# A change to a kernel

A Trainium2 kernel in raw Bass. Each change is traced through the code before it is run; then its result is given, and at the end why.

## The inputs

The reference program's inputs, by name, type and shape:

~~~text
x: float32 [1250, 768]
src: int32 [40000]
dst: int32 [40000]
L0_gnn_W1: float32 [768, 1024]
L0_gnn_a_src1: float32 [4, 256]
L0_gnn_a_dst1: float32 [4, 256]
L0_gnn_b1: float32 [1024]
L0_gnn_g1: float32 [1024]
L0_gnn_be1: float32 [1024]
L0_gnn_Wr1: float32 [768, 1024]
L0_gnn_br1: float32 [1024]
L0_gnn_W2: float32 [1024, 768]
L0_gnn_a_src2: float32 [1, 768]
L0_gnn_a_dst2: float32 [1, 768]
L0_gnn_b2: float32 [768]
L0_gnn_g2: float32 [768]
L0_gnn_be2: float32 [768]
L0_gnn_Wr2: float32 [1024, 768]
L0_gnn_br2: float32 [768]
L0_ffn_W1: float32 [8, 768, 384]
L0_ffn_b1: float32 [8, 384]
L0_ffn_W2: float32 [8, 384, 768]
L0_ffn_b2: float32 [8, 768]
L0_ffn_Wr: float32 [768, 8]
L0_ffn_br: float32 [8]
~~~

## The kernel

This version passes the check below. Parts that the changes do not touch are left out, as marked.

~~~python
from contextlib import ExitStack
import numpy as np
import concourse.bass as bass
from concourse import mybir
F32 = mybir.dt.float32
BF16 = mybir.dt.bfloat16
I32 = mybir.dt.int32
U32 = mybir.dt.uint32
I16 = mybir.dt.int16
U16 = mybir.dt.uint16
ALU = mybir.AluOpType
ACT = mybir.ActivationFunctionType
AX = mybir.AxisListType.X
ds = bass.ds
N, D = 1250, 768
TP, NT = 125, 10
H, HC = 4, 256
C1 = H * HC
NE = 40000
EG, CG, EK = 80, 4, 125
NCH = EG * CG
GC = 8
WD, NW = 25, 50
# ... lines 24 to 31 stand in the diff
KF = FI // 128
CAP = 1280
XR = D + 1 + E
NONE = 1 << 20
NEG = -1.0e30
# ... lines 37 to 40 left out
XW = HC + 1
# ... lines 42 to 45 left out
PASSES = 2 * H
EBUF = 4
# ... lines 48 to 51 left out
PAIR = ((0, 1), (2, 4), (5, 6))
# ... lines 53 to 55 left out
        self.eng, self.sem, self.base, self.n = eng, sem, 0, 0
    def link(self, ins):
        self.n += 1
        ins.then_inc(self.sem, 1)
        self.eng.wait_ge(self.sem, self.base + self.n)
# ... lines 61 to 67 left out
def gnn_ffn(nc, x, src, dst, W1, a_src1, a_dst1, b1, g1, be1, Wr1, br1, W2, a_src2, a_dst2, b2, g2, be2, Wr2,
            br2, F1, fb1, F2, fb2, Fr, fbr, out):
    res1_d = nc.dram_tensor("res1_d", (NT, TP, C1), F32, kind="Internal").ap()
    xr_d = nc.dram_tensor("xr_d", (NT, TP, D), F32, kind="Internal").ap()
    adm_d = nc.dram_tensor("adm_d", (2, H, NT, TP), F32, kind="Internal").ap()
    xs_d = nc.dram_tensor("xs_d", (E * CAP, XR), F32, kind="Internal").ap()
    out_t = out.rearrange("(t p) d -> t p d", p=TP)
    with ExitStack() as ctx:
        def region(name, words):
            return ctx.enter_context(nc.sbuf_tensor(name, [128, words], F32))
# ... lines 78 to 90 stand in the diff
                v = reg[0:rows, at[0]:at[0] + words]
                at[0] += words
                assert at[0] <= reg.shape[1], (at[0], reg.shape)
                return v
            return take
        def r3(v, a):
            return v.rearrange("p (a b) -> p a b", a=a)
        k = carver(RK)
        ident = k(128)
        upper = k(TP, TP)
        identb = k(63).bitcast(BF16)[0:TP, 0:TP]
        negib = k(63).bitcast(BF16)[0:TP, 0:TP]
# ... lines 103 to 109 stand in the diff
        rstd = k(1, TP)
        mhalf = k(1, TP)
        pause = k(1, TP)
        mx = r3(k(H * NT, TP), H)
        tneg = r3(k(H * NT, TP), H)
        negm = r3(k(H * NT, TP), H)
        adm = k(2 * H * NT, TP).rearrange("p (q h t) -> p q h t", q=2, h=H)
        rden = r3(k(NT * H, TP), NT)
# ... lines 118 to 135 left out
        nm2 = k(2, TP)
        gsum = k(2, TP)
        gex = r3(k(2 * 8, TP), 2)
        lgk = r3(k(2 * 8, TP), 2)
        tok = k(NT, TP).bitcast(I32)
# ... lines 141 to 148 stand in the diff
        xn = [RB[0:TP, i * D:(i + 1) * D] for i in range(2)]
        jnk = r3(RB[:, 2 * D:3 * D], 3)
        zrow = RB[:, 3 * D:3 * D + XR]
        a = carver(RW2)
        ohk = a(OB * GC * NT * WD // 2, TP).bitcast(BF16).rearrange("p (s c q) -> p s c q", s=OB, c=GC)
        ohq = a(OB * GC * TP // 2, TP).bitcast(BF16).rearrange("p (s w) -> p s w", s=OB)
        qT = a(NCH + 16, TP)
        keyT = a(NCH + 16, TP)
        winb = a(NT * WD // 2, TP).bitcast(I16)
        iq = a(63, TP).bitcast(BF16)[:, 0:TP]
        zb = a(NT * PW // 2, TP).bitcast(BF16)
        jmax1 = a(N, TP)
        tab_i = a(NW, 1).bitcast(I32)
        tab_f = r3(a(4 * NW, 1), 4)
        gmm = a(2 * CG, EG)
# ... lines 164 to 171 stand in the diff
        e_i = r3(c(2 * CG * EK, EG).bitcast(I32), 2)
        e_f = r3(c(2 * CG * EK, EG), 2)
        e_b = c(CG * EK, EG)
        e_q = c(CG * EK, EG)
        as_bc = r3(RW1[0:TP, 0:H * N], H)
        lmt = RW1[0:TP, H * N:H * N + N // 2].bitcast(BF16).rearrange("p (m d) -> p m d", m=NT)
        jmax = [RB[0:TP, 0:N], jmax1]
        rst = RB[0:TP, N:N + C1]
        admT = RW1[0:2 * H * NT, H * N + N // 2:H * N + N // 2 + TP]
        rrow = [RW2[0:TP, 0:2 * N]] + [RX[0:TP, i * 2 * N:(i + 1) * 2 * N] for i in range(3)]
        ering = RW2[0:TP, K1 * D:K1 * D + EBUF * N].rearrange("p (s q d) -> p s q d", s=EBUF, q=2)
        hb = RW1[0:TP, 0:NT * H * XW].rearrange("p (t h c) -> p t h c", t=NT, h=H)
        bia = r3(RB[0:TP, 0:3 * C1], 3)
        w2s = r3(RW2[:, 0:K1 * D], K1)
        wr2s = r3(RW2[:, K1 * D:2 * K1 * D], K1)
        off2 = RW1[0:TP, 2 * KD * C1 - D:2 * KD * C1]
        s0 = NT * 2 * DW
        hn = [RW1[0:TP, NT * H * XW:NT * H * XW + C1], RXL[0:TP, s0:s0 + C1]]
        stg = [RXL[0:TP, s0 + C1 + i * D:s0 + C1 + (i + 1) * D] for i in range(2)]
        xl2 = RXL[0:TP, 0:s0].rearrange("p (t c w) -> p t c w", t=NT, c=2)
        c = carver(RX)
        rsb = c(C1, TP)
        br1_bc = c(C1, TP)
        h1T_1, h1T_0, h1T_2 = (r3(c(K1 * TP), K1) for _ in range(3))
# ... lines 196 to 198 left out
        lmt2 = RW1[0:TP, 4 * N:5 * N].bitcast(BF16).rearrange("p (s m d) -> p s m d", s=2, m=NT)
        jas2 = RW1[0:TP, 0:4 * D].rearrange("p (s m c w) -> p s m c w", s=2, m=2, c=2)
        jmax2 = r3(RW1[0:TP, 2 * N:4 * N], 2)
        c = carver(RX)
        r2row = c(2 * N, TP)
        p2 = [RW1[0:TP, m * N:(m + 1) * N] for m in range(NT - 1)] + [c(N, TP)]
# ... lines 205 to 210 left out
        WE = KD * FI + KF * D
        WRING = 4
        wbuf = RW2X[:, 0:WRING * WE]
        d = carver(RXL[:, s0:NT * H * XW])
# ... lines 215 to 219 left out
        n_f = d(8, 1)
# ... lines 221 to 229 left out
        xfT = r3(d(KD * TP), KD)
        hb2.append(d(D, TP))
        f = carver(RW1)
        xs = f(XR)
        xsT = r3(f(KD * 128), KD)
# ... lines 235 to 248 left out
        PSA = ctx.enter_context(nc.psum_tensor("PSA", [128, 8 * 512], F32))
        ps = [PSA[:, i * 512:(i + 1) * 512] for i in range(8)]
        ld_x0 = sem("ld_x0")
        ld_x1 = sem("ld_x1")
        ld_x = sem("ld_x")
# ... lines 254 to 260 stand in the diff
        consts = sem("consts")
        dve_own = sem("dve_own")
        pool_own = sem("pool_own")
        edges_ready = sem("edges_ready")
# ... lines 265 to 267 left out
        table_ready = sem("table_ready")
        wa1_step = sem("wa1_step")
        wa1_ready = sem("wa1_ready")
        var_ready = sem("var_ready")
        rstd_ready = sem("rstd_ready")
        xn_ready = sem("xn_ready")
        xt_turned = sem("xt_turned")
        xt_ready = sem("xt_ready")
        dense_done = sem("dense_done")
# ... lines 277 to 284 stand in the diff
        hist_kept = sem("hist_kept")
        res1_stored = sem("res1_stored")
        ones_ready = sem("ones_ready")
        asb_done = sem("asb_done")
# ... lines 289 to 298 left out
        rrow_loaded = [sem(f"rrow_loaded{h}") for h in range(H)]
# ... lines 300 to 375 left out
        def step_wait(eng, i):
            p, m = divmod(i, NT)
# ... lines 378 to 381 left out
        def rows(eng, o, i, s):
            eng.dma_start(o[0:112], i[0:112]).then_inc(s, 16)
            eng.dma_start(o[112:TP], i[112:TP]).then_inc(s, 16)
        @block.sync
        def _(sp):
            x_t = x.rearrange("(t p) d -> t p d", p=TP)
            rows(sp, xall[:, 0, :], x_t[0], ld_x0)
# ... lines 389 to 410 stand in the diff
            sp.wait_ge(admT_ready, 1)
            sp.dma_start(adm_d.rearrange("q h t d -> (q h t) d"), admT).then_inc(adm_stored, 16)
            sp.wait_ge(adm_stored, 16)
            for h in range(1, H):
# ... lines 415 to 424 left out
            for m, w in enumerate((b1, g1, be1)):
                sp.dma_start(bia[:, m, :], w[None, :].to_broadcast([TP, C1])).then_inc(ld_bias, 16)
            sp.wait_ge(tile_done, HT * 6)
            sp.dma_start(br1_bc, br1[None, :].to_broadcast([TP, C1])).then_inc(ld_br1, 16)
            rows(sp, rsb, res1_d[0], res_loaded)
            sp.wait_ge(h1_ready, 1)
            rows(sp, rsb, res1_d[1], res_loaded)
# ... lines 432 to 435 left out
            for m in range(2):
                if m == 1:
                    sp.wait_ge(h1_ready, 2)
                    rows(sp, rsb, res1_d[2], res_loaded)
                sp.dma_start(wr2s[:, :, m * D2:(m + 1) * D2],
                             Wr2[:, m * D2:(m + 1) * D2].rearrange("(k p) c -> p k c", p=128)).then_inc(ld_wr2[m], 16)
            def store_xr(t):
                sp.wait_ge(xr_ready, t + 1)
                rows(sp, xr_d[t], stg[t % 2], xr_stored[t % 2])
            def load_x(t):
                rows(sp, xin, x_t[t], x_loaded)
            for t in range(NT):
                if t >= 2:
                    sp.wait_ge(h1_ready, t + 1)
                if 2 <= t < NT - 1:
                    rows(sp, rsb, res1_d[t + 1], res_loaded)
# ... lines 452 to 463 left out
            def load_expert(e):
                w0 = (e % WRING) * WE
                sp.dma_start(wbuf[:, w0:w0 + KD * FI].rearrange("p (k f) -> p k f", k=KD),
                             F1[e].rearrange("(k p) f -> p k f", p=128)).then_inc(w_in[e], 16)
                sp.dma_start(wbuf[:, w0 + KD * FI:w0 + WE].rearrange("p (k f) -> p k f", k=KF),
                             F2[e].rearrange("(k p) f -> p k f", p=128)).then_inc(w_in[e], 16)
            def load_xr(t):
                rows(sp, xr[t % 2], xr_d[t], xr_loaded[t % 2])
# ... lines 472 to 479 left out
            for t in range(NT):
# ... lines 481 to 485 left out
                rows(sp, out_t[t], xr[t % 2], x1_stored[t % 2])
# ... lines 487 to 490 left out
            for e in range(2):
                sp.wait_ge(w_in[e], 32)
                sp.sem_inc(w_ready, 1)
# ... lines 494 to 498 left out
            for e in range(2, E):
# ... lines 500 to 504 left out
                sp.sem_inc(w_ready, 1)
# ... lines 506 to 508 left out
        def _(pool):
# ... lines 510 to 519 left out
            own.link(g.iota(iscr[0:NW, 0:2 * NCH], pattern=[[-999, 2], [1, CG], [CG, EG]], base=1000, channel_multiplier=0))
            own.link(g.tensor_copy(gi.rearrange("p a b -> p (a b)"), iscr[0:NW, 0:2 * NCH]))
            own.link(g.iota(iscr[0:NW, 0:2], pattern=[[WD, 2]], base=0, channel_multiplier=WD))
            g.tensor_copy(wlo, iscr[0:NW, 0:1])
            own.link(g.tensor_copy(wsc, iscr[0:NW, 1:2]))
# ... lines 525 to 528 left out
            g.memset(qT[:, NCH:NCH + 16], 0.0)
            g.memset(tab_f, 0.0)
            g.memset(keyT[:, NCH:NCH + 16], -5000.0).then_inc(tabs_ready, 1)
# ... lines 532 to 544 left out
            g.memset(acum, 0.0).then_inc(consts, 1)
# ... lines 546 to 551 left out
            pool.wait_ge(wa1_ready, 1)
            g.memset(xl[:, :, :, HC:XW], 1.0).then_inc(ones_ready, 1)
# ... lines 554 to 622 left out
        def _(dve):
            v = nc.vector
            own = Chain(dve, dve_own)
            def norm_stats(t):
                if t >= 2:
                    dve.wait_ge(rstd_ready, t)
                for m in range(2):
                    own.link(v.bn_stats(bst[:, m, :], xall[:, t, m * (D // 2):(m + 1) * (D // 2)]))
                v.memset(pause, 0.0)
                own.link(v.bn_aggr(mv, bst))
                v.tensor_scalar(nmean, mv[:, 0:1], -1.0, None, ALU.mult)
                v.tensor_scalar(veps, mv[:, 1:2], EPS, None, ALU.add).then_inc(var_ready, 1)
# ... lines 635 to 638 left out
            norm_stats(0)
# ... lines 640 to 649 left out
            v.tensor_tensor(gbc, ones[0:EG, None, 0:NW].to_broadcast([EG, 2 * CG, NW]),
                            gmm[:, :, None].to_broadcast([EG, 2 * CG, NW]), ALU.mult).then_inc(edges_ready, 1)
            dve.wait_ge(edges_turned, 1)
            v.tensor_copy(qT[:, 0:NCH].rearrange("p (g c) -> p c g", c=CG), r3(ps[4][0:TP, 0:NCH], CG))
            v.tensor_copy(keyT[:, 0:NCH].rearrange("p (g c) -> p c g", c=CG), r3(ps[5][0:TP, 0:NCH], CG))
            dve.wait_ge(tabs_ready, 1)
            own.link(v.tensor_scalar(win_in[:, 0, :], ps[2][0:NW, 0:NCH], wsc, None, ALU.is_lt))
            own.link(v.scalar_tensor_tensor(win_in[:, 0, :], ps[3][0:NW, 0:NCH], wlo, win_in[:, 0, :], ALU.is_ge, ALU.mult))
            own.link(v.scalar_tensor_tensor(win_in[:, 1, :], win_in[:, 0, :], -1000.0, gi[:, 0, :], ALU.mult, ALU.add))
            own.link(v.tensor_tensor(win_in[:, 0, :], win_in[:, 0, :], gi[:, 1, :], ALU.mult))
            own.link(v.tensor_reduce(lhc[:, 0:1], win_in[:, 1, :], AX, ALU.min))
            own.link(v.tensor_reduce(lhc[:, 1:2], win_in[:, 0, :], AX, ALU.max))
            own.link(v.tensor_scalar(lhc[:, 0:1], lhc[:, 0:1], float(NCH - 1), None, ALU.min))
# ... lines 663 to 667 left out
            own.link(v.tensor_copy(tab_f[:, 0:2, :], ps[2][0:1, 0:128].rearrange("p (a b) -> p a b", a=2)[:, :, 0:NW]))
            turns = [tab_f[:, i, :].rearrange("p (a b) -> p b a", b=OB) for i in range(4)]
            for b in range(OB):
                last = v.tensor_tensor_scan(turns[2][:, b, :], ones[0:1, 0:NW // OB], turns[1][:, b, :], 0.0, ALU.mult, ALU.add)
# ... lines 672 to 675 left out
            v.tensor_copy(tab_i, tab_f[:, 3, :]).then_inc(table_ready, 1)
            dve.wait_ge(ld_x1, 32)
            norm_stats(1)
            dve.wait_ge(table_ready, 1)
            def window(w):
                b = w % OB
                word = dve.value_load(tab_i[0:1, w:w + 1], min_val=512, max_val=(1 << 24) - 1)
                lo = dve.snap(word & 511)
                trips = dve.snap((word >> 9) & 63).with_bounds(min_val=1, max_val=MT)
                off = dve.snap(word >> 15).with_bounds(min_val=0, max_val=MT * NW // OB)
                with dve.Fori(0, trips) as r:
                    dve.wait_ge(onehot_free[b], dve.snap(off + r + 1))
                    g0 = dve.snap(r * GC + lo).with_bounds(min_val=0, max_val=NCH - 1)
                    for c in range(GC):
                        v.tensor_scalar(ohk[:, b, c, :], winb, keyT[:, c:c + NCH][:, ds(g0, 1)], -float(WD * w), ALU.subtract,
                                        ALU.is_equal)
# ... lines 692 to 726 stand in the diff
                    i = t * H + h
                    if t == 0:
                        dve.wait_ge(asb_kept, 3 * h + 3)
                    if h == 0:
# ... lines 731 to 733 left out
                    v.tensor_tensor_reduce(out=jmax[i % 2], in0=as_bc[:, h, :], in1=PSA[0:TP, LM[t % 2]:LM[t % 2] + N],
                                           scale=1.0, scalar=3 * NEG, op0=ALU.add, op1=ALU.max,
                                           accum_out=mx[:, h, t:t + 1]).then_inc(max_step, 1)
            dve.wait_ge(max_step, H * NT)
            ad1 = as_ad[:, :, H:2 * H].rearrange("p t h -> p h t")
# ... lines 739 to 742 left out
            def join(i):
                dve.wait_ge(exp_ready, i + 1)
                e = ering[:, i % EBUF]
                v.tensor_tensor(e[:, 0], e[:, 0], e[:, 1], ALU.max).then_inc(exp_joined, 1)
            def weigh(i):
                p, m = divmod(i, NT)
                dve.wait_ge(exp_joined, i + 1)
                e = ering[:, i % EBUF, 0]
                v.scalar_tensor_tensor(e, e, 2.0, cnt[:, m, (p % 2) * HN:(p % 2 + 1) * HN], ALU.min,
                                       ALU.mult).then_inc(prob_ready, 1)
            def ln_scale(t, h0, h1):
                if h0 == 0:
                    dve.wait_ge(hb_kept, HT * (PASSES - 2) + t + 1)
                    own.link(v.tensor_scalar(rden[:, t, :], hb[:, t, :, HC], 1e-16, None, ALU.add))
# ... lines 757 to 763 left out
                for h in range(h0, h1):
                    last = v.scalar_tensor_tensor(hn[t % 2][:, h * HC:(h + 1) * HC], hb[:, t, h, 0:HC], rden[:, t, h:h + 1],
                                                  bia[:, 0, h * HC:(h + 1) * HC], ALU.mult, ALU.add)
# ... lines 767 to 773 left out
            def ln_gain(t, c0, c1):
                own.link(v.scalar_tensor_tensor(hn[t % 2][:, c0:c1], hn[t % 2][:, c0:c1], mv[:, 0:1], bia[:, 1, c0:c1],
                                                ALU.subtract, ALU.mult))
            def ln_shift(t, c0, c1):
                dve.wait_ge(rstd_ready, NT + t + 1)
                own.link(v.scalar_tensor_tensor(hn[t % 2][:, c0:c1], hn[t % 2][:, c0:c1], rstd, bia[:, 2, c0:c1],
                                                ALU.mult, ALU.add))
            def ln_relu(t, c0, c1):
                dve.wait_ge(res_loaded, 32 * (t + 1))
                own.link(v.scalar_tensor_tensor(hn[t % 2][:, c0:c1], hn[t % 2][:, c0:c1], 0.0, rsb[:, c0:c1], ALU.max, ALU.add))
            def ln_bias(t, c0, c1):
                if t == 0:
                    dve.wait_ge(ld_br1, 16)
                last = v.tensor_tensor(hn[t % 2][:, c0:c1], hn[t % 2][:, c0:c1], br1_bc[:, c0:c1], ALU.add)
                if c1 == C1:
                    last.then_inc(h1_ready, 1)
            early = [[(ln_scale, 0, 2)], [(ln_scale, 2, 4)], [(ln_stats, 0)], [(ln_stats, 1)],
                     [(ln_gain, 0, C1 // 2)], [(ln_gain, C1 // 2, C1)], [(ln_shift, 0, C1 // 2)], [(ln_shift, C1 // 2, C1)]]
            late = [(ln_relu, 0, C1), (ln_bias, 0, C1)]
# ... lines 793 to 803 left out
            def as2(t):
                dve.wait_ge(proj_kept, 2 * t + 2)
                for m, col in enumerate((as2c, ad2c)):
                    last = v.tensor_tensor_reduce(
                        out=jas2[:, t % 2, m],
                        in0=xl2[:, t, :, 0:D2], in1=a2bc[:, m], scale=1.0, scalar=0.0, op0=ALU.mult, op1=ALU.add,
                        accum_out=col[:, t:t + 1])
# ... lines 811 to 821 left out
            def ln_tile(t):
                ln_scale(t, 0, H)
                ln_stats(t, 0)
                ln_stats(t, 1)
                ln_gain(t, 0, C1)
                ln_shift(t, 0, C1)
                ln_relu(t, 0, C1)
                ln_bias(t, 0, C1)
# ... lines 830 to 842 left out
            for t in range(NT):
# ... lines 844 to 848 left out
                v.tensor_tensor_reduce(out=jmax2[:, t % 2, :], in0=as2_bc, in1=PSA[0:TP, LM2[t % 2]:LM2[t % 2] + N], scale=1.0,
                                       scalar=3 * NEG, op0=ALU.add, op1=ALU.max,
                                       accum_out=mx[:, 0, t:t + 1]).then_inc(max2_step, 1)
# ... lines 852 to 872 left out
            def d_norm(t):
                b = t % 2
                c0, c1 = PAIR[t % 3]
                dve.wait_ge(row2_done, t + 1)
                own.link(v.tensor_scalar(rden2[:, b:b + 1], ps[c0][0:TP, D2:DW], 1e-16, None, ALU.add))
                own.link(v.reciprocal(rden2[:, b:b + 1], rden2[:, b:b + 1]))
                for m, c in enumerate((c0, c1)):
# ... lines 880 to 935 left out
                d_xf(t)
            d_top(NT - 1)
            d_pos(NT - 1)
            dve.wait_ge(count_done, 1)
# ... lines 940 to 946 stand in the diff
                                     incl[:, None, 0:E - 1].to_broadcast([1, 32, E - 1]), ALU.is_ge))
            own.link(v.tensor_tensor(hops, past, jump[:, None, 0:E - 1].to_broadcast([1, 32, E - 1]), ALU.mult))
            v.tensor_reduce(slot_f[:, 0, :], past, AX, ALU.add)
            own.link(v.tensor_reduce(slot_f[:, 1, :], hops, AX, ALU.add))
            own.link(v.scalar_tensor_tensor(slot_f[:, 1, :], iota32, 128.0, slot_f[:, 1, :], ALU.mult, ALU.add))
            own.link(v.tensor_scalar(slot_f[:, 1, :], slot_f[:, 1, :], float(E * CAP - 128), None, ALU.min))
            own.link(v.tensor_tensor(hops, past, n_f[:, None, 0:E - 1].to_broadcast([1, 32, E - 1]), ALU.mult))
# ... lines 954 to 989 left out
        @block.scalar
        def _(act):
            s = nc.scalar
            def xt_keep(t):
# ... lines 994 to 1008 stand in the diff
                if t >= 2:
# ... lines 1010 to 1035 stand in the diff
                    act.wait_ge(hist_kept, NP)
                else:
# ... lines 1038 to 1053 stand in the diff
                    act.wait_ge(asb_done, i + 1)
                    s.copy(as_bc[:, h, b0 * TP:(b0 + nb) * TP], ps[2 + i % 3][0:TP, 0:nb * TP]).then_inc(asb_kept, 1)
# ... lines 1056 to 1066 stand in the diff
            def exps(p, m):
                h, i = p // 2, p * NT + m
                if m == 0 and p % 2 == 0:
                    if h:
                        act.wait_ge(rrow_loaded[h], 32)
                    else:
                        act.wait_ge(rrow_kept, 5)
                if i >= EBUF:
                    step_wait(act, i - EBUF)
                for q, bias in enumerate((as_ad[:, m, h:h + 1], as_sl[:, m, h:h + 1])):
                    r0 = (p % 2) * N + q * HN
                    last = s.activation(ering[:, i % EBUF, q], rrow[h][:, r0:r0 + HN], ACT.Exp, bias=bias)
                last.then_inc(exp_ready, 1)
            def hb_keep(p, i):
                n = HT * p + i
                act.wait_ge(tile_done, n + 1)
                s.copy(hb[:, (p % 2) * HT + i, p // 2, :], ps[n % 7][0:TP, 0:XW]).then_inc(hb_kept, 1)
            def h1_keep(t):
                for m in range(2):
                    act.wait_ge(h1_turned, 2 * t + m + 1)
                    s.copy(h1T[t % 3][:, 4 * m:4 * m + 4, :], r3(ps[5 + m][:, 0:4 * TP], 4)).then_inc(h1_kept, 1)
            def proj_keep(t):
                for m in range(2):
                    act.wait_ge(proj_done, 2 * t + m + 1)
# ... lines 1091 to 1104 stand in the diff
                        exps(p, m)
                    if p and m == 2:
                        for i in range(3):
                            hb_keep(p - 1, i)
# ... lines 1109 to 1125 left out
            for c, (b0, nb) in enumerate(CHUNKS):
                act.wait_ge(asb2_done, c + 1)
                s.copy(as2_bc[:, b0 * TP:(b0 + nb) * TP], ps[c][0:TP, 0:nb * TP]).then_inc(asb2_kept, 1)
            for t in range(2, NT):
                mask2(t)
            for c in range(5):
                act.wait_ge(rrow2_done, c + 1)
                s.copy(r2row[:, c * 500:(c + 1) * 500], ps[RR2[c]][0:TP, 0:500]).then_inc(rrow2_kept, 1)
# ... lines 1134 to 1141 left out
            for t in range(NT):
                act.wait_ge(xf_turned, t + 1)
                s.copy(xfT[:, 0:4, :], r3(ps[3][:, 0:4 * TP], 4)).then_inc(xf_kept, 1)
                s.copy(xfT[:, 4:6, :], r3(ps[7][:, 0:2 * TP], 2)).then_inc(xf_kept, 1)
                act.wait_ge(gate_arg, t + 1)
                s.activation(gex[:, t % 2, :], lgk[:, t % 2, :], ACT.Exp, bias=nmx[:, t % 2:t % 2 + 1],
                             accum_out=gsum[:, t % 2:t % 2 + 1]).then_inc(gate_exp, 1)
# ... lines 1149 to 1152 left out
            def xs_keep(n):
# ... lines 1154 to 1156 left out
                s.copy(xsT[:, 0:4, :], r3(ps[0][:, 0:512], 4)).then_inc(xs_kept, 1)
                s.copy(xsT[:, 4:6, :], r3(ps[1][:, 0:256], 2)).then_inc(xs_kept, 1)
                at = tg_at(n)
                s.copy(tgr[:, ds(at, 1 + E)].bitcast(I32), xs[:, D:XR].bitcast(I32)).then_inc(tg_kept, 1)
# ... lines 1161 to 1165 left out
            def bias2(n):
# ... lines 1167 to 1171 left out
                s.copy(gate_now, tgr[:, ds(at, 1)]).then_inc(gate_set, 1)
# ... lines 1173 to 1177 left out
            def h_keep(n):
# ... lines 1179 to 1181 left out
                s.copy(hT, r3(ps[3][:, 0:FI], KF)).then_inc(h_kept, 1)
# ... lines 1183 to 1198 left out
            s.copy(pausea, one8[:, 0:1])
        @block.tensor
        def _(pe):
            mm = nc.tensor.matmul
            tr = nc.tensor.transpose
            idt = ident[0:TP, 0:TP]
            def turn_x(t):
                pe.wait_ge(xn_ready, t + 1)
                if t:
                    pe.wait_ge(xt_ready, 2 * t)
# ... lines 1209 to 1231 stand in the diff
                bank = ps[2 + w % 2][0:TP, 0:NT * PW]
                mm(bank, zb[:, 0:TP], zb, start=True, stop=False, skip_group_check=True)
                for i in range(2):
                    n = 2 * w + i
                    b = n % OB
                    word = pe.value_load(tab_i[0:1, n:n + 1], min_val=512, max_val=(1 << 24) - 1)
                    trips = pe.snap((word >> 9) & 63).with_bounds(min_val=1, max_val=MT)
                    off = pe.snap(word >> 15).with_bounds(min_val=0, max_val=MT * NW // OB)
                    hp = r3(bank, NT)[:, :, i * WD:(i + 1) * WD]
                    with pe.Fori(0, trips) as r:
                        pe.wait_ge(onehot_ready[b], pe.snap(off + r + 1))
                        for c in range(GC):
                            last = mm(hp, ohq[:, b, c * TP:(c + 1) * TP], r3(ohk[:, b, c, :], NT), start=False,
                                      stop=False, skip_group_check=True)
                        last.then_inc(onehot_free[b], 1)
                d0 = w * PW
                for t in range(d0 // TP, (d0 + PW - 1) // TP + 1):
                    n0, n1 = max(d0, t * TP), min(d0 + PW, (t + 1) * TP)
                    last = mm(ps[2 + w % 2][0:TP, t * PW + n0 - d0:t * PW + n1 - d0], identb, identb[:, n0 - t * TP:n1 - t * TP],
                              start=False, stop=True, skip_group_check=True)
                last.then_inc(hist_done, 1)
            for b in range(OB):
                pe.sem_inc(onehot_free[b], 1)
            pe.wait_ge(ident_ready, 1)
            turn_x(0)
            pe.wait_ge(edges_ready, 1)
            for c in range(CG):
                tr(ps[4][0:TP, c * EG:(c + 1) * EG], e_q[:, c * EK:(c + 1) * EK], ident[0:EG, 0:EG])
                tr(ps[5][0:TP, c * EG:(c + 1) * EG], e_b[:, c * EK:(c + 1) * EK], ident[0:EG, 0:EG])
            for i in range(2 * CG):
                last = mm(ps[2 + i // CG][0:NW, i % CG * EG:(i % CG + 1) * EG], gbc[:, i, :], ident[0:EG, 0:EG], start=True,
# ... lines 1263 to 1293 stand in the diff
            def mask_turn(t, lm0, src):
                for m in range(NT):
                    c0 = lm0 + m * TP
                    cut = min(TP, -c0 % 512)
                    for n0, n1 in ((0, cut), (cut, TP)):
# ... lines 1299 to 1318 stand in the diff
            mask_turn(0, LM[0], lmt).then_inc(lm_done, 1)
            for h in range(H):
                for c, (b0, nb) in enumerate(CHUNKS):
                    i = 3 * h + c
                    if i >= 3:
                        pe.wait_ge(asb_kept, i - 2)
                    for m in range(nb):
# ... lines 1326 to 1340 stand in the diff
                    pe.wait_ge(rrow_kept, c - 2)
                for n in range(4):
                    half, q, i = (4 * c + n) // 10, (4 * c + n) // 5 % 2, (4 * c + n) % 5
                    last = spread(ps[bank][0:TP, n * TP:(n + 1) * TP], adm[:, q, h, half * HT + i:half * HT + i + 1])
# ... lines 1345 to 1351 left out
                for m in range(2):
                    for q in range(4):
                        last = tr(ps[5 + m][:, q * TP:(q + 1) * TP], hn[t % 2][:, (4 * m + q) * 128:(4 * m + q + 1) * 128], idt)
                    last.then_inc(h1_turned, 1)
# ... lines 1356 to 1366 stand in the diff
                for m in range(NT):
                    pe.wait_ge(prob_ready, p * NT + m + 1)
                    for i in range(HT):
                        n = HT * p + i
# ... lines 1371 to 1374 left out
                        last = mm(ps[n % 7][0:TP, 0:XW], ering[:, (p * NT + m) % EBUF, 0, i * TP:(i + 1) * TP],
                                  xl[:, m, p // 2, :], start=(m == 0), stop=(m == NT - 1))
# ... lines 1377 to 1380 left out
            def proj(t):
# ... lines 1382 to 1386 left out
                for m in range(2):
                    for kk in range(K1):
                        last = mm(ps[m][0:TP, 0:D2], h1T[t % 3][:, kk, :], w2s[:, kk, m * D2:(m + 1) * D2], start=(kk == 0),
                                  stop=(kk == K1 - 1))
                    last.then_inc(proj_done, 1)
            def res2(t, i0, i1):
                if i0 == 0 and t:
                    pe.wait_ge(xr_ready, t)
                for i in range(i0, i1):
                    m, kk = divmod(i, K1)
                    if t == 0 and kk == 0:
                        pe.wait_ge(ld_wr2[m], 16)
                    last = mm(ps[RB2[m]][0:TP, 0:D2], h1T[t % 3][:, kk, :], wr2s[:, kk, m * D2:(m + 1) * D2], start=(kk == 0),
                              stop=(kk == K1 - 1))
                if i1 == 2 * K1:
# ... lines 1402 to 1433 left out
            for c in range(5):
                for n in range(4):
                    q, i = divmod(4 * c + n, NT)
# ... lines 1437 to 1439 left out
            def d_row(t, m):
# ... lines 1441 to 1443 left out
                for c in range(2):
                    last = mm(ps[PAIR[t % 3][c]][0:TP, 0:DW - c], p2[m][:, t * TP:(t + 1) * TP], xl2[:, m, c, 0:DW - c],
# ... lines 1446 to 1448 left out
            def d_route(t):
# ... lines 1450 to 1455 left out
                for kk in range(KD):
                    last = tr(ps[(3, 7)[kk // 4]][:, (kk % 4) * TP:(kk % 4 + 1) * TP], xfr[t % 2][:, kk * 128:(kk + 1) * 128],
                              idt)
                last.then_inc(xf_turned, 1)
            def d_logits(t):
                pe.wait_ge(xf_kept, 2 * t + 2)
                for kk in range(KD):
                    last = mm(ps[7][0:TP, 256:264], xfT[:, kk, :], wr_sb[:, kk, :], start=(kk == 0), stop=(kk == KD - 1))
                last.then_inc(router_done, 1)
            def d_rank(t):
                pe.wait_ge(top_ready, t + 1)
                mm(ps[7][0:TP, 272:280], upper[0:TP, :], ohs, start=True, stop=False)
                mm(ps[7][0:TP, 272:280], ones[0:TP, 0:TP], acum, start=False, stop=True).then_inc(rank_done, 1)
# ... lines 1469 to 1490 left out
            mm(ps[7][0:1, 0:8], ones[0:TP, 0:1], acum, start=True, stop=True).then_inc(count_done, 1)
            def expert(n):
                return pe.value_load(slot_i[0:1, 0, ds(n, 1)], min_val=0, max_val=E - 1)
            def xs_turn(n):
# ... lines 1495 to 1497 left out
                for kk in range(KD):
                    last = tr(ps[kk // 4][:, (kk % 4) * 128:(kk % 4 + 1) * 128], xs[:, kk * 128:(kk + 1) * 128], ident)
                last.then_inc(xs_turned, 1)
            def mm1(n):
# ... lines 1502 to 1507 left out
                for kk in range(KD):
                    last = mm(ps[2][:, 0:FI], xsT[:, kk, :], wbuf[:, ds(w0 + kk * FI, FI)], start=(kk == 0),
                              stop=(kk == KD - 1))
                last.then_inc(mm1_done, 1)
            def mm2(n):
                e = expert(n)
                w0 = pe.snap((e % WRING) * WE + KD * FI, min_val=0, max_val=WRING * WE)
# ... lines 1515 to 1517 left out
                for kk in range(KF):
                    for c in range(2):
                        last = mm(ps[4 + c][:, 0:384], hT[:, kk, :], wbuf[:, ds(w0 + kk * D + c * 384, 384)],
                                  start=(kk == 0), stop=(kk == KF - 1))
                last.then_inc(mm2_done, 1)
            def h_turn(n):
# ... lines 1524 to 1526 left out
                for kk in range(KF):
                    last = tr(ps[3][:, kk * 128:(kk + 1) * 128], gb[:, kk * 128:(kk + 1) * 128], ident)
# ... lines 1529 to 1558 left out
~~~

## The check

Each version is built for the chip and then run in the instruction-level simulator with its race detector on. The run must end, and the outputs must be finite and agree with the reference within bounds. A version can fail by a data race, a semaphore race, a deadlock, NaN or inf, wrong values, a read of memory that it has not written, or a refusal by the build. The simulator fills memory that was never written with NaN and refuses most reads of bytes that still belong to an earlier tile.

## Change 1, to the kernel above

~~~diff
--- before.py
+++ after.py
@@ -24,8 +24,9 @@
 OB = 5
 PW, NP = 2 * WD, NW // 2
 MT = -(-NCH // GC)
-WIN = (0, 2, 3, 3, 3, 3, 3, 3, 3, 2)
-SM0 = 6
+R0 = 6
+WIN = (2, 2, 2, 2, 2, 2, 3, 3, 3, 2)
+W1C = C1 + 8
 KD, K1 = D // 128, C1 // 128
 X2 = 2 * D
 E, FI = 8, 384
@@ -78,13 +79,13 @@
         def sem(name):
             return ctx.enter_context(nc.semaphore(name))
         RX = region("RX", NT * D)
-        RW1 = region("RW1", KD * 2 * C1)
+        RW1 = region("RW1", KD * (W1C + C1))
         RC = region("RC", NT * N // 2)
         RW2X = region("RW2X", K1 * X2 + NT * H * XW)
         RW2 = RW2X[:, 0:K1 * X2]
         RXL = RW2X[:, K1 * X2:K1 * X2 + NT * H * XW]
         RB = region("RB", 3 * C1 + 16)
-        RK = region("RK", 1324)
+        RK = region("RK", 1276)
         def carver(reg):
             at = [0]
             def take(words, rows=128):
@@ -103,7 +104,6 @@
         ones = k(TP)
         as_ad = r3(k(NT * 8, TP), NT)
         as_sl = r3(k(NT * H, TP), NT)
-        wa1 = r3(k(KD * 8), KD)
         bst = k(2 * 6, TP).rearrange("p (a b) -> p a b", a=2)
         mv = k(2, TP)
         veps = k(1, TP)
@@ -141,8 +141,8 @@
         wr_sb = r3(k(KD * E), KD)
         xall = r3(RX[0:TP, :], NT)
         xTt = [r3(RX[:, t * D:t * D + KD * TP], KD) for t in range(NT)]
-        w1s = r3(RW1[:, 0:KD * C1], KD)
-        wr1s = r3(RW1[:, KD * C1:2 * KD * C1], KD)
+        w1s = r3(RW1[:, 0:KD * W1C], KD)
+        wr1s = r3(RW1[:, KD * W1C:KD * (W1C + C1)], KD)
         xl = RXL[0:TP, :].rearrange("p (t h c) -> p t h c", t=NT, h=H)
         cnt = RC[0:TP, :].bitcast(U16).rearrange("p (m d) -> p m d", m=NT)
         abc = r3(RXL[:, 8 * H * XW:8 * H * XW + 2 * C1], 2)
@@ -164,8 +164,9 @@
         wlo = a(1, NW)
         wsc = a(1, NW)
         lhc = a(4, NW)
-        gi = r3(a(2 * NCH, NW), 2)
-        win_in = r3(a(2 * NCH, NW), 2)
+        rst_e = [a(C1, TP) for _ in range(2)]
+        gi = r3(rst_e[0][0:NW, 0:2 * NCH], 2)
+        win_in = r3(rst_e[1][0:NW, 0:2 * NCH], 2)
         iscr = jmax1[:, 0:2 * NCH].bitcast(I32)
         gbc = r3(jmax1[0:EG, 2 * NCH:2 * NCH + 2 * CG * NW], 2 * CG)
         c = carver(RC)
@@ -254,7 +255,7 @@
         ld_e = sem("ld_e")
         ld_a = sem("ld_a")
         ld_w1 = [sem(f"ld_w1_{j}") for j in range(2)]
-        ld_wr1 = sem("ld_wr1")
+        ld_wr1 = [sem(f"ld_wr1_{j}") for j in range(2)]
         ld_br1 = sem("ld_br1")
         ident_ready = sem("ident_ready")
         tabs_ready = sem("tabs_ready")
@@ -277,8 +278,6 @@
         dense_act = sem("dense_act")
         res1_done = sem("res1_done")
         res1_kept = sem("res1_kept")
-        small_done = sem("small_done")
-        small_kept = sem("small_kept")
         onehot_ready = [sem(f"onehot_ready{i}") for i in range(OB)]
         onehot_free = [sem(f"onehot_free{i}") for i in range(OB)]
         hist_done = sem("hist_done")
@@ -389,22 +388,27 @@
             sp.dma_start(e_i[:, 0, :], src.rearrange("(g e) -> g e", g=EG)).then_inc(ld_e, 16)
             sp.dma_start(e_i[:, 1, :], dst.rearrange("(g e) -> g e", g=EG)).then_inc(ld_e, 16)
             for j in range(2):
-                sp.dma_start(w1s[:, :, j * 512:(j + 1) * 512],
-                             W1[:, j * 512:(j + 1) * 512].rearrange("(k p) c -> p k c", p=128)).then_inc(ld_w1[j], 16)
+                sp.dma_start(wr1s[:, :, j * 512:(j + 1) * 512],
+                             Wr1[:, j * 512:(j + 1) * 512].rearrange("(k p) c -> p k c", p=128)).then_inc(ld_wr1[j], 16)
                 if j == 0:
                     rows(sp, xall[:, 1, :], x_t[1], ld_x1)
             rows(sp, xall[:, 2:NT, :], x_t[2:NT].rearrange("t p d -> p t d"), ld_x)
             sp.dma_start(abc[:, 0, :], a_src1.rearrange("h c -> (h c)")[None, :].to_broadcast([128, C1])).then_inc(ld_a, 16)
             sp.dma_start(abc[:, 1, :], a_dst1.rearrange("h c -> (h c)")[None, :].to_broadcast([128, C1])).then_inc(ld_a, 16)
-            sp.dma_start(wr1s, Wr1.rearrange("(k p) c -> p k c", p=128)).then_inc(ld_wr1, 16)
+            for j in range(2):
+                sp.dma_start(w1s[:, :, j * 512:(j + 1) * 512],
+                             W1[:, j * 512:(j + 1) * 512].rearrange("(k p) c -> p k c", p=128)).then_inc(ld_w1[j], 16)
             def zero_rows(rows_d, i):
                 sp.dma_start(rows_d.rearrange("(p a) d -> p a d", p=128)[:, 8 * i:8 * i + 8, :],
                              zrow[:, None, :].to_broadcast([128, 8, XR])).then_inc(xs_zeroed, 16)
             sp.wait_ge(consts, 1)
+            for t in range(R0 // 2):
+                sp.wait_ge(res1_kept, 2 * t + 2)
+                rows(sp, res1_d[t], rst_e[t % 2], res1_stored)
             for t in range(NT):
-                sp.wait_ge(dense_act, min(2 * t + 4, 2 * NT))
+                sp.wait_ge(dense_act, 3 * t + 3)
                 zero_rows(xs_d, t)
-            for t in range(NT):
+            for t in range(R0 // 2, NT):
                 sp.wait_ge(res1_kept, 2 * t + 2)
                 rows(sp, res1_d[t], rst, res1_stored)
             sp.wait_ge(res1_stored, 32 * NT)
@@ -692,35 +696,33 @@
                     v.tensor_tensor(r3(ohq[:, b, :], GC), iq[:, None, :].to_broadcast([TP, GC, TP]),
                                     qT[:, ds(g0, GC)][:, :, None].to_broadcast([TP, GC, TP]),
                                     ALU.is_equal).then_inc(onehot_ready[b], 1)
-            def wa1_part(i0, i1):
-                for i in range(i0, i1):
+            def wa1_sums():
+                dve.wait_ge(ld_a, 32)
+                for i in range(2 * H * KD):
                     kk, m, h = i // (2 * H), i // H % 2, i % H
+                    if kk == 0 and m == 0 and h % 2 == 0:
+                        dve.wait_ge(ld_w1[h // 2], 16)
                     if i >= 3:
                         dve.wait_ge(wa1_step, i - 2)
                     v.tensor_tensor_reduce(
                         out=jnk[:, i % 3, :], in0=w1s[:, kk, h * HC:(h + 1) * HC], in1=abc[:, m, h * HC:(h + 1) * HC],
                         scale=1.0, scalar=0.0, op0=ALU.mult, op1=ALU.add,
-                        accum_out=wa1[:, kk, m * H + h:m * H + h + 1]).then_inc(wa1_step, 1)
-            w = 0
-            for t in range(NT):
-                for i in range(WIN[t]):
-                    if i == 0 and t < NT - 1:
-                        if t == 1:
-                            dve.wait_ge(ld_x, 32)
-                        norm_stats(t + 1)
-                    window(2 * w)
-                    window(2 * w + 1)
-                    if w == 2:
-                        dve.wait_ge(ld_a, 32)
-                        dve.wait_ge(ld_w1[0], 16)
-                        dve.wait_ge(ld_w1[1], 16)
-                    if 2 <= w < 14:
-                        wa1_part(4 * (w - 2), 4 * (w - 1))
-                    if w == 14:
-                        dve.wait_ge(wa1_step, 2 * H * KD)
-                        dve.sem_inc(wa1_ready, 1)
-                    w += 1
-            dve.wait_ge(small_kept, NT)
+                        accum_out=w1s[:, kk, C1 + m * H + h:C1 + m * H + h + 1]).then_inc(wa1_step, 1)
+                dve.wait_ge(wa1_step, 2 * H * KD)
+                dve.sem_inc(wa1_ready, 1)
+            for p in range(NP):
+                if p == 1:
+                    dve.wait_ge(ld_x, 32)
+                t = {0: 2, 1: 3, 2: 4, 4: 5, 6: 6, 8: 7, 10: 8, 12: 9}.get(p)
+                window(2 * p)
+                window(2 * p + 1)
+                if p == 1:
+                    wa1_sums()
+                if t is not None:
+                    if t == 2:
+                        dve.wait_ge(ld_x, 32)
+                    norm_stats(t)
+            dve.wait_ge(dense_act, 3 * NT)
             own.link(v.tensor_scalar(as_sl, as_ad[:, :, 0:H], SLOPE, None, ALU.mult))
             for t in range(NT):
                 for h in range(H):
@@ -940,7 +942,7 @@
             own.link(v.tensor_copy(cnt_f, ps[7][0:1, 0:8]))
             own.link(v.tensor_scalar(n_f, cnt_f, 1.0 / 128, 127.0 / 128 - 0.498, ALU.mult, ALU.add))
             own.link(v.tensor_scalar(n_f, n_f, MAGIC, -MAGIC, ALU.add, ALU.add))
-            own.link(v.tensor_scalar(n_f, n_f, 1.0, None, ALU.max))
+            own.link(v.tensor_scalar(n_f[:, 0:1], n_f[:, 0:1], 1.0, None, ALU.max))
             own.link(v.tensor_tensor_scan(incl, one8, n_f, 0.0, ALU.mult, ALU.add))
             own.link(v.tensor_scalar(jump, n_f, -128.0, float(CAP), ALU.mult, ALU.add))
             own.link(v.tensor_tensor(past, iota32[:, :, None].to_broadcast([1, 32, E - 1]),
@@ -994,15 +996,19 @@
                 act.wait_ge(xt_turned, t + 1)
                 s.copy(xTt[t][:, 0:4, :].rearrange("p a b -> p (a b)"), ps[6][:, 0:4 * TP]).then_inc(xt_ready, 1)
                 s.copy(xTt[t][:, 4:6, :].rearrange("p a b -> p (a b)"), ps[7][:, 0:2 * TP]).then_inc(xt_ready, 1)
-            def dense_keep(t, j):
-                act.wait_ge(dense_done, 2 * t + j + 1)
-                s.copy(xl[:, t, 2 * j:2 * j + 2, 0:HC], r3(ps[j][0:TP, :], 2)).then_inc(dense_act, 1)
+            def dense_keep(t, c):
+                act.wait_ge(dense_done, 3 * t + c + 1)
+                if c == 0:
+                    last = s.copy(xl[:, t, 0:2, 0:HC], r3(ps[0][0:TP, :], 2))
+                elif c == 1:
+                    last = s.copy(xl[:, t, 2, 0:HC], ps[1][0:TP, 0:HC])
+                else:
+                    s.copy(xl[:, t, 3, 0:HC], ps[4][0:TP, 0:HC])
+                    last = s.copy(as_ad[:, t, :], ps[4][0:TP, HC:HC + 8])
+                last.then_inc(dense_act, 1)
             def hist_keep(w):
                 act.wait_ge(hist_done, w + 1)
                 s.copy(cnt[:, :, w * PW:(w + 1) * PW], r3(ps[2 + w % 2][0:TP, 0:NT * PW], NT)).then_inc(hist_kept, 1)
-            def small_keep(t):
-                act.wait_ge(small_done, t + 1)
-                s.copy(as_ad[:, t, :], ps[5][0:TP, 400:408]).then_inc(small_kept, 1)
             def norm(t):
                 b = t % 2
                 act.wait_ge(rstd_ready, t + 1)
@@ -1010,26 +1016,36 @@
                     act.wait_ge(xt_turned, t - 1)
                 s.activation(xn[b], xall[:, t, :], ACT.Identity, bias=nm2[:, b:b + 1],
                              scale=rs2[:, b:b + 1]).then_inc(xn_ready, 1)
+            def res_keep(n):
+                t, j = divmod(n, 2)
+                act.wait_ge(res1_done, n + 1)
+                if j == 0 and t in (2,):
+                    act.wait_ge(res1_stored, 32 * (t - 1))
+                if j == 0 and t > R0 // 2:
+                    act.wait_ge(res1_stored, 32 * t)
+                to = rst_e[t % 2] if n < R0 else rst
+                s.copy(to[:, j * 512:(j + 1) * 512], ps[j][0:TP, :]).then_inc(res1_kept, 1)
             xt_keep(0)
-            w = 0
-            a = 0
+            for t in range(R0 // 2):
+                res_keep(2 * t)
+                norm(t + 1)
+                if t:
+                    hist_keep(t - 1)
+                res_keep(2 * t + 1)
+                xt_keep(t + 1)
+            hist_keep(1)
+            w = 2
             for t in range(NT):
                 dense_keep(t, 0)
-                if t:
-                    hist_keep(w)
-                    if t >= SM0:
-                        small_keep(a)
-                        a += 1
-                if t + 1 < NT:
-                    norm(t + 1)
+                if t + 4 < NT:
+                    norm(t + 4)
+                hist_keep(w)
                 dense_keep(t, 1)
-                if t + 1 < NT:
-                    xt_keep(t + 1)
+                dense_keep(t, 2)
+                if t + 4 < NT:
+                    xt_keep(t + 4)
                 for i in range(1, WIN[t]):
                     hist_keep(w + i)
-                    if t >= SM0 and a < NT:
-                        small_keep(a)
-                        a += 1
                 w += WIN[t]
             def mask(t):
                 if t == 0:
@@ -1038,16 +1054,10 @@
                     act.wait_ge(lm_done, t)
                 s.activation(lmt, cnt[:, :, t * TP:(t + 1) * TP], ACT.Relu, bias=ones[0:TP, 0:1],
                              scale=-1.0).then_inc(lmt_ready, 1)
-            def res_keep(n):
-                t, j = divmod(n, 2)
-                act.wait_ge(res1_done, n + 1)
-                if t and j == 0:
-                    act.wait_ge(res1_stored, 32 * t)
-                s.copy(rst[:, j * 512:(j + 1) * 512], ps[j][0:TP, :]).then_inc(res1_kept, 1)
-            act.wait_ge(dense_act, 2 * NT)
+            act.wait_ge(dense_act, 3 * NT)
             mask(0)
-            res_keep(0)
-            res_keep(1)
+            res_keep(R0)
+            res_keep(R0 + 1)
             for h in range(H):
                 for c, (b0, nb) in enumerate(CHUNKS):
                     i = 3 * h + c
@@ -1056,11 +1066,10 @@
                 if h == 0:
                     mask(1)
             for t in range(1, NT):
-                res_keep(t + 1)
+                res_keep(R0 + t + 1)
                 if t + 1 < NT:
                     mask(t + 1)
-            res_keep(NT + 1)
-            res_keep(NT + 2)
+            res_keep(2 * NT - 3)
             def rrow_keep(c):
                 act.wait_ge(rrow_done, c + 1)
                 s.copy(rrow[0][:, c * 500:(c + 1) * 500], ps[5 + c % 3][0:TP, 0:500]).then_inc(rrow_kept, 1)
@@ -1091,14 +1100,13 @@
                     s.copy(xl2[:, t, m, 0:D2], ps[m][0:TP, 0:D2]).then_inc(proj_kept, 1)
             for c in range(5):
                 rrow_keep(c)
-            res_keep(NT + 3)
+            res_keep(2 * NT - 2)
             act.wait_ge(adm_turned, 1)
             s.copy(admT, ps[7][0:2 * H * NT, 0:TP]).then_inc(admT_ready, 1)
             for i in range(EBUF):
                 exps(0, i)
-                res_keep(NT + 4 + i)
-            for i in range(NT + 4 + EBUF, 2 * NT):
-                res_keep(i)
+                if i == 0:
+                    res_keep(2 * NT - 1)
             for p in range(PASSES):
                 for m in range(NT):
                     if p * NT + m >= EBUF:
@@ -1209,23 +1217,34 @@
                 for kk in range(KD):
                     last = tr(ps[6 + kk // 4][:, (kk % 4) * TP:(kk % 4 + 1) * TP], xn[t % 2][:, kk * 128:(kk + 1) * 128], idt)
                 last.then_inc(xt_turned, 1)
-            def dense(t, j):
-                if t == 0:
-                    pe.wait_ge(ld_w1[j], 16)
+            def res1(n):
+                t, j = divmod(n, 2)
+                if n < 2:
+                    pe.wait_ge(ld_wr1[n], 16)
                 else:
-                    pe.wait_ge(dense_act, 2 * t - 1 + j)
+                    pe.wait_ge(res1_kept, n - 1)
+                if n == R0:
+                    pe.wait_ge(dense_act, 3 * NT)
                 for kk in range(KD):
-                    last = mm(ps[j][0:TP, :], xTt[t][:, kk, :], w1s[:, kk, j * 512:(j + 1) * 512], start=(kk == 0),
+                    last = mm(ps[j][0:TP, :], xTt[t][:, kk, :], wr1s[:, kk, j * 512:(j + 1) * 512], start=(kk == 0),
+                              stop=(kk == KD - 1))
+                last.then_inc(res1_done, 1)
+            def dense(t, c):
+                bank, c0, c1 = ((0, 0, 2 * HC), (1, 2 * HC, 3 * HC), (4, 3 * HC, W1C))[c]
+                if t:
+                    pe.wait_ge(dense_act, 3 * t - 2 + c)
+                elif c == 0:
+                    pe.wait_ge(ld_w1[0], 16)
+                    pe.wait_ge(res1_kept, R0 - 1)
+                elif c == 1:
+                    pe.wait_ge(ld_w1[1], 16)
+                    pe.wait_ge(res1_kept, R0)
+                else:
+                    pe.wait_ge(wa1_ready, 1)
+                for kk in range(KD):
+                    last = mm(ps[bank][0:TP, 0:c1 - c0], xTt[t][:, kk, :], w1s[:, kk, c0:c1], start=(kk == 0),
                               stop=(kk == KD - 1))
                 last.then_inc(dense_done, 1)
-            def small(t):
-                if t == 0:
-                    pe.wait_ge(wa1_ready, 1)
-                else:
-                    pe.wait_ge(small_kept, t)
-                for kk in range(KD):
-                    last = mm(ps[5][0:TP, 400:408], xTt[t][:, kk, :], wa1[:, kk, :], start=(kk == 0), stop=(kk == KD - 1))
-                last.then_inc(small_done, 1)
             def hist(w):
                 if w >= 2:
                     pe.wait_ge(hist_kept, w - 1)
@@ -1263,31 +1282,32 @@
                           stop=True)
             last.then_inc(edges_turned, 1)
             pe.wait_ge(xt_ready, 2)
-            dense(0, 0)
+            res1(0)
             pe.wait_ge(range_cols, 1)
             mm(ps[2][0:1, 0:NW], lhc[:, 0:1], ident[0:NW, 0:NW], start=True, stop=True)
             mm(ps[2][0:1, 64:64 + NW], lhc[:, 2:3], ident[0:NW, 0:NW], start=True, stop=True).then_inc(range_rows, 1)
-            w = 0
-            a = 0
+            res1(1)
+            pe.wait_ge(consts, 1)
+            pe.wait_ge(table_ready, 1)
+            turn_x(1)
+            for t in range(1, R0 // 2):
+                pe.wait_ge(xt_ready, 2 * t + 2)
+                res1(2 * t)
+                hist(t - 1)
+                res1(2 * t + 1)
+                turn_x(t + 1)
+            hist(1)
+            w = 2
             for t in range(NT):
-                if t:
-                    pe.wait_ge(xt_ready, 2 * t + 2)
-                    dense(t, 0)
-                    hist(w)
-                    if t >= SM0:
-                        small(a)
-                        a += 1
+                pe.wait_ge(xt_ready, 2 * t + 2)
+                dense(t, 0)
+                hist(w)
                 dense(t, 1)
-                if t == 0:
-                    pe.wait_ge(consts, 1)
-                    pe.wait_ge(table_ready, 1)
-                if t + 1 < NT:
-                    turn_x(t + 1)
+                dense(t, 2)
+                if t + 4 < NT:
+                    turn_x(t + 4)
                 for i in range(1, WIN[t]):
                     hist(w + i)
-                    if t >= SM0 and a < NT:
-                        small(a)
-                        a += 1
                 w += WIN[t]
             def spread(out, col):
                 return mm(out, col.to_broadcast([TP, TP]), idt, start=True, stop=True)
@@ -1299,20 +1319,8 @@
                         if n1 > n0:
                             last = mm(PSA[0:TP, c0 + n0:c0 + n1], src[:, m, :], negib[:, n0:n1], start=True, stop=True)
                 return last
-            def res1(n):
-                t, j = divmod(n, 2)
-                if n == 0:
-                    pe.wait_ge(ld_wr1, 16)
-                    pe.wait_ge(dense_act, 2 * NT)
-                if n >= 2:
-                    pe.wait_ge(res1_kept, n - 1)
-                for kk in range(KD):
-                    last = mm(ps[j][0:TP, :], xTt[t][:, kk, :], wr1s[:, kk, j * 512:(j + 1) * 512], start=(kk == 0),
-                              stop=(kk == KD - 1))
-                last.then_inc(res1_done, 1)
-            res1(0)
-            res1(1)
-            pe.wait_ge(small_kept, NT)
+            res1(R0)
+            res1(R0 + 1)
             pe.wait_ge(xt_ready, 2 * NT)
             pe.wait_ge(hist_kept, NP)
             pe.wait_ge(lmt_ready, 1)
@@ -1326,15 +1334,14 @@
                         last = spread(ps[2 + i % 3][0:TP, m * TP:(m + 1) * TP], as_ad[:, b0 + m, h:h + 1])
                     last.then_inc(asb_done, 1)
             for t in range(1, NT):
-                res1(t + 1)
+                res1(R0 + t + 1)
                 pe.wait_ge(lmt_ready, t + 1)
                 if t == 1:
                     pe.wait_ge(asb_kept, 3 * H)
                 else:
                     pe.wait_ge(max_step, H * (t - 1))
                 mask_turn(t, LM[t % 2], lmt).then_inc(lm_done, 1)
-            res1(NT + 1)
-            res1(NT + 2)
+            res1(2 * NT - 3)
             def rrow_turn(h, c):
                 bank = 5 + c % 3
                 if c >= 3:
@@ -1356,11 +1363,10 @@
             pe.wait_ge(adm_ready, 1)
             for c in range(5):
                 rrow_turn(0, c)
-            res1(NT + 3)
+            res1(2 * NT - 2)
             pe.wait_ge(rrow_kept, 3)
             tr(ps[7][0:2 * H * NT, 0:TP], adm.rearrange("p q h t -> p (q h t)"), idt).then_inc(adm_turned, 1)
-            for n in range(NT + 4, 2 * NT):
-                res1(n)
+            res1(2 * NT - 1)
             pe.wait_ge(res1_kept, 2 * NT)
             pe.wait_ge(ones_ready, 1)
             for p in range(PASSES):
~~~

### Trace

1. Hunks in order.
 - Constants: `SM0` goes. `R0 = 6` and `W1C = C1 + 8` (1032) arrive, and `WIN` changes.
 - Regions: RW1 is KD*(1032+1024), and RK drops from 1324 to 1276.
 - `wa1` leaves RK. `w1s` gets 8 extra columns, and `wr1s` starts at word 6192.
 - `rst_e` is carved twice from RW2; `gi` and `win_in` become views of it.
 - `ld_wr1` becomes two semaphores; `small_done` and `small_kept` go.
 - SP: Wr1 loads before W1, three stores leave from `rst_e`, and `dense_act` is counted in threes.
 - DVE: `wa1_sums` writes into `w1s`; `norm_stats` is rescheduled.
 - `n_f` max covers one column only.
 - ACT and PE: `dense` is in three parts on banks 0, 1 and 4; six `res1` parts run first, and the tail indices of `res1` shift.

2. Space. RK loses KD*8 = 48 words, and 1324-48 = 1276. RW1 gains 48. RW2 holds 8*1536 = 12288 words. The carve is 5000+2500+336+336+125+63+250+1250+50+200+8+1+1+4 = 10124, plus 2*1024 for `rst_e` = 12172. In bytes that is 48688 of 49152 per partition, so the carver's assert holds.

3. RW1 aliases. `w1s` ends at 6192. `as_bc` covers 0:5000, `lmt` 5000:5625 and `admT` 5625:5750. These lie below `wr1s`, which late `res1` calls still read. `mask(0)` writes `lmt` after `act.wait_ge(dense_act, 3 * NT)`, when `w1s` is dead. `hb` (0:10280) covers `wr1s`, but PE waits `res1_kept, 2 * NT` before its first pass. Closed.

4. `WIN` sums to 2*6+3*3+2 = 23, and with hist(0) and hist(1) ahead the total is 25 = NP. The loop starts at `w = 2` and ends at 25 on both PE and ACT.

5. `gi = r3(rst_e[0][0:NW, 0:2 * NCH], 2)` is words 0:640 on partitions 0:50 of `rst_e[0]`. Pool writes it with `own.link(g.tensor_copy(gi...` . DVE reads `gi[:, 0, :]` (words 0:320) and `gi[:, 1, :]` (words 320:640) while forming `win_in`, after `dve.wait_ge(edges_turned, 1)` and `dve.wait_ge(tabs_ready, 1)`. The new writer is ACT: `s.copy(to[:, j * 512:(j + 1) * 512], ps[j][0:TP, :])` with n = 0, so `to = rst_e[0]`, words 0:512, partitions 0:125. The two overlap on partitions 0:50, words 0:512.

6. What holds ACT's n = 0 copy behind the DVE reads? ACT runs `xt_keep(0)` (wait `xt_turned` 1), then `res_keep(0)` with `act.wait_ge(res1_done, n + 1)`, that is 1. No `res1_stored` wait applies at t = 0. On PE, `res1(0)` follows `last.then_inc(edges_turned, 1)` and `pe.wait_ge(xt_ready, 2)`, then waits only `ld_wr1[0]`.
 The wait that implies DVE has finished with `gi` is `pe.wait_ge(range_cols, 1)`, and it stands after `res1(0)`. `edges_turned` releases DVE's reads; it does not report their end. `xt_ready` comes from ACT's own copies of x, and `ld_wr1[0]` from a DMA that SP issues without a wait on DVE in the printed lines. No path leads from the two `gi` reads to the ACT write.

7. Could another edge supply it? `res1(0)` writes bank 0, and the DVE chain reads banks 2 and 3, so no bank wait joins them. `xn_ready` for tile 0 precedes `edges_turned` on PE, hence precedes the reads. The Trainium skill's architecture page says engines run in parallel and synchronise only through semaphores. That leaves a write-after-read with no order: ACT on `rst_e[0]` against DVE on `gi`. Slow DMA may make the reads finish first in time, but that is timing and not an order.

8. Is `win_in` on `rst_e[1]` the same? `res_keep(2)` needs `res1_done` 3, and PE issues `res1(2)` after `range_cols` and `table_ready`, both downstream of DVE's last `win_in` reads. Closed. `res_keep(1)` writes words 512:1024 of `rst_e[0]`, and `res1(1)` follows `range_cols`, so it is ordered.

9. Stores from `rst_e`. SP stores tile 0 at `res1_kept` 2 and tile 1 at 4, without waiting for tile 0's completion; each `rows` adds 16+16 to the single `res1_stored`. ACT at t = 2, j = 0 waits `32 * (t - 1)` = 32 before overwriting `rst_e[0]`. By then both stores may be in flight with 64 increments owed. Half of tile 0 plus half of tile 1 meets 32.
 The skill's DMA page warns of this: completion is not FIFO per issuing engine, and two DMAs in flight sharing a semaphore can satisfy an early wait. This is a second fault, a semaphore race, at a later point. At t = 4 the wait is 128 with four stores issued, so it is exact; later waits are exact too.

10. `dense` banks. For t > 0 the wait is 3t-2+c, the count at which the (t-1, c) copy has completed: t = 1, c = 0 gives 1; t = 9, c = 2 gives 27. At t = 0, `res1_kept` 5 and 6 free banks 0 and 1 after n = 4 and 5. Bank 4 held the turned edges; `wa1_ready` comes from DVE after it copied them. The extra `w1s` columns are written by `accum_out` before `wa1_ready`. c = 0 and c = 1 read only columns up to 768, so the unwritten columns are not read.

11. `abc` lies in `xl` tiles 8 and 9. `dense_keep` reaches them only after c = 2 of tile 0, which needs `wa1_ready`. The ones column waits `wa1_ready` in Pool.

12. Deadlock. DVE does `norm_stats(1)` before the windows and `norm_stats(2)` after window 1. PE's turn_x(1) needs ACT `norm(1)`, which needs `res_keep(0)`, those statistics and Pool's `rstd_ready`. hist(0) needs windows 0 and 1. turn_x(3) needs `norm_stats(3)`, after `wa1_sums`, which waits on W1 and `ld_a` loads that wait on nothing here. W1 is queued ahead of SP's `consts` wait. No cycle appears.

13. The `n_f` change leaves experts 1..7 without a floor of 1. With 1250 tokens over 8 experts an empty one is unlikely; a zero would give an expert no tile in the `past` sum. What the hidden expert loop does then is left out.

14. Two faults remain. The `gi` overwrite (steps 5 to 7) involves the first `res1` copy, well before the third tile's wait in step 9, and follows from printed lines on every schedule as an absent order. The forecast is a data race on `rst_e[0]`, with the `res1_stored` wait of 32 as the next candidate.

Verdict before the run: it fails with a data race (chance of passing: 4 in 100).

### Result

The version failed with a data race.

~~~text
RaceCondition: Single-core race (core 0)
WRITE(RW2X) without proper synchronization with prior op READ(RW2X) which is DVE instruction #20, but this WRITE is only synchronized with DVE instructions through #15.
Prior Instruction I-738 : DVE TensorScalarPtr wait:S[dve_own]>=12 out=[dt.float32@RW2X_set+11468:[[22568, 50], [1, 320]]] in=[dt.float32@RW2X_set+11148:[[22568, 50], [1, 320]], -1000, dt.float32@RW2X_set+10124:[[22568, 50], [1, 320]]] op0=AluOpType.mult reverse0=False op1=AluOpType.add reverse1=False apply_transpose=False is_tensor_scalar_addr=False is_scalar_tensor_tensor=True is_tensor_tensor_scan=False negate_second_output=False  update:S[dve_own]++1
Current Instruction I-7478 : ACT TensorCopy wait:S[res1_done]>=1 out=[dt.float32@RW2X_set+10124:[[22568, 125], [1, 512]]] in=[dt.float32@PSA_set:[[4096, 125], [1, 512]]]  update:S[res1_kept]++1
~~~

## Trying a fix

Steps 5 to 7 found this. I-738 (DVE #20) reads `gi[:, 0, :]` at word 10124; ACT's I-7478 writes `rst_e[0]` there, ordered only through DVE #15. ACT must wait for `range_cols`. Step 9's early wait and the doubled `hist(1)` and `hist_keep(1)` are mended too.

~~~diff
--- before.py
+++ after.py
@@ -1021,5 +1021,5 @@
                 act.wait_ge(res1_done, n + 1)
                 if j == 0 and t in (2,):
-                    act.wait_ge(res1_stored, 32 * (t - 1))
+                    act.wait_ge(res1_stored, 32 * t)
                 if j == 0 and t > R0 // 2:
                     act.wait_ge(res1_stored, 32 * t)
@@ -1027,4 +1027,5 @@
                 s.copy(to[:, j * 512:(j + 1) * 512], ps[j][0:TP, :]).then_inc(res1_kept, 1)
             xt_keep(0)
+            act.wait_ge(range_cols, 1)
             for t in range(R0 // 2):
                 res_keep(2 * t)
@@ -1034,5 +1035,4 @@
                 res_keep(2 * t + 1)
                 xt_keep(t + 1)
-            hist_keep(1)
             w = 2
             for t in range(NT):
@@ -1297,5 +1297,4 @@
                 res1(2 * t + 1)
                 turn_x(t + 1)
-            hist(1)
             w = 2
             for t in range(NT):
~~~

DVE likely raises `range_cols` after its linked `gi` reads and without needing `res1(0)`, so the wait orders the copy and closes no cycle. Waiting for 64 counts both issued stores exactly. With `R0 = 6` both loops already handle window pairs 0 and 1; 2 + 23 = 25 then holds, and `norm_stats(t + 4)` follows pair 2t + 2, as ACT needs for t up to 5. No space changes. Left-out Pool lines remain the risk. Chance of passing: 80 in 100.

The patched version passed the check.

The run confirms the four edits together, not any alone; the patched version was not run on a chip. The patch cures the fault. That `range_cols` rises after the `gi` reads was a guess at a left-out line, which the pass supports. The wait for 64 is exact, but gives up overlap between tile 1's store and tile 2's first copy. One semaphore per `rst_e` buffer would be another place to mend that.

## Why change 1 failed

The rule, that an overwrite must be ordered after earlier reads of the same bytes, comes from the message. In the kernel before the change, `gi` and `win_in` had their own carve, and `res_keep(0)` wrote `rst` in RB after the dense phase.

A run on a chip can go wrong: the Trainium skill's architecture page says engines synchronise only through semaphores and calls unsynchronised access a real hazard. If ACT wins, the window ranges come from residual data. Whether timing hides this on a chip is not run.

The trace in hindsight. Steps 5 to 7 decided it, naming the pair, the overlap and the late `range_cols` wait.

Step 4 is false: "the total is 25 = NP". The loop over `range(1, R0 // 2)` takes t = 1 and 2, so it already calls `hist(0)` and `hist(1)`. The extra `hist(1)` and `hist_keep(1)` make 2 + 1 + 23 = 26 calls. Step 14's "Two faults remain" therefore misses this third; the patched version deletes both extra calls. Their effect was not run.

Step 9's early wait becomes 64 in the patched version; the failing run stopped at the `gi` race and did not test it. Step 3's "`hb` (0:10280) covers `wr1s`" is false: they overlap only in words 6192:10280, but the wait it names still holds. Steps 6 and 8 rested on the left-out `range_cols` increment, step 13 on the left-out expert loop.

To carry over. When scratch is re-viewed as a buffer that another engine fills earlier than before, trace a semaphore from the scratch's last read to the first new write; when a prologue is peeled off a loop, list its calls by index on each engine.
